# Batch 0's value copy and query/key duplication handed from the vector engine to the scalar engine, with the last norm roots interleaved

A Trainium2 kernel in raw Bass, reviewed for correctness before it was run.

## The reference

~~~python
import numpy as np
import jax
import jax.numpy as jnp
def _softmax(x, axis=-1):
    return jax.nn.softmax(x, axis=axis)
def _gelu(x):
    return jax.nn.gelu(x, approximate=True)
def _silu(x):
    return jax.nn.silu(x)
def _sigmoid(x):
    return jax.nn.sigmoid(x)
def _layernorm(x, axis=-1, eps=1e-05):
    m = jnp.mean(x, axis=axis, keepdims=True)
    v = jnp.var(x, axis=axis, keepdims=True)
    return (x - m) / jnp.sqrt(v + eps)
def _scatter_add(tgt, idx, src, axis=0):
    return tgt.at[idx].add(src)
def _segment_sum(src, seg, n):
    return jax.ops.segment_sum(src, seg, n)
kernel_name = 'mk_prb_d1_jaxref_r8_c9dc63'
def setup_inputs(seed: int=0):
    np.random.seed(seed)
    _w = jnp.asarray
    def _L0_attn_setup():
        import jax, jax.numpy as jnp
        import numpy as np
        HEADS = 16
        SCALE = 8.0
        EPS = 1e-12
        def _l2norm(t):
            n = jnp.sqrt(jnp.sum(t * t, axis=-1, keepdims=True))
            return t / jnp.maximum(n, EPS)
        key = jax.random.key(seed)
        k0, k1, k2, k3, k4 = jax.random.split(key, 5)
        b, n, d = (1, 512, 128)
        w_scale = 1.0 / np.sqrt(d)
        return {'x': jax.random.normal(k0, (b, n, d), dtype=jnp.float32), 'Wq': jax.random.normal(k1, (d, d), dtype=jnp.float32) * w_scale, 'Wk': jax.random.normal(k2, (d, d), dtype=jnp.float32) * w_scale, 'Wv': jax.random.normal(k3, (d, d), dtype=jnp.float32) * w_scale, 'Wo': jax.random.normal(k4, (d, d), dtype=jnp.float32) * w_scale}
    _L0_attn_in = _L0_attn_setup()
    def _L0_ffn_setup():
        import jax, jax.numpy as jnp
        import numpy as np
        B, S, H, M, E, K = (4, 256, 128, 512, 8, 2)
        key = jax.random.key(seed)
        ks = jax.random.split(key, 6)
        x = jax.random.normal(ks[0], (B, S, H), dtype=jnp.float32)
        Wr = jax.random.normal(ks[1], (E, H), dtype=jnp.float32) * (1.0 / np.sqrt(H))
        W1 = jax.random.normal(ks[2], (E, M, H), dtype=jnp.float32) * np.sqrt(2.0 / (H + M))
        b1 = jax.random.normal(ks[3], (E, M), dtype=jnp.float32) * 1e-06
        W2 = jax.random.normal(ks[4], (E, H, M), dtype=jnp.float32) * np.sqrt(2.0 / (H + M))
        b2 = jax.random.normal(ks[5], (E, H), dtype=jnp.float32) * 1e-06
        return {'x': x, 'Wr': Wr, 'W1': W1, 'b1': b1, 'W2': W2, 'b2': b2}
    _L0_ffn_in = _L0_ffn_setup()
    _d = {'L0_attn_x': _L0_attn_in['x'], 'L0_attn_Wq': _L0_attn_in['Wq'], 'L0_attn_Wk': _L0_attn_in['Wk'], 'L0_attn_Wv': _L0_attn_in['Wv'], 'L0_attn_Wo': _L0_attn_in['Wo'], 'L0_ffn_Wr': _L0_ffn_in['Wr'], 'L0_ffn_W1': _L0_ffn_in['W1'], 'L0_ffn_b1': _L0_ffn_in['b1'], 'L0_ffn_W2': _L0_ffn_in['W2'], 'L0_ffn_b2': _L0_ffn_in['b2']}
    _x0 = _d['L0_attn_x']
    _d['L0_attn_x'] = jax.random.normal(jax.random.fold_in(jax.random.key(seed), 1), (16, 512, 128), dtype=_x0.dtype)
    del _x0
    return _d
def reference(L0_attn_x, L0_attn_Wq, L0_attn_Wk, L0_attn_Wv, L0_attn_Wo, L0_ffn_Wr, L0_ffn_W1, L0_ffn_b1, L0_ffn_W2, L0_ffn_b2):
    def _L0_attn_ref(x, Wq, Wk, Wv, Wo):
        import jax, jax.numpy as jnp
        import numpy as np
        HEADS = 16
        SCALE = 8.0
        EPS = 1e-12
        def _l2norm(t):
            n = jnp.sqrt(jnp.sum(t * t, axis=-1, keepdims=True))
            return t / jnp.maximum(n, EPS)
        b, n, d = x.shape
        h = HEADS
        dh = d // h
        def proj(W):
            y = jnp.einsum('bnd,df->bnf', x, W)
            return y.reshape(b, n, h, dh).transpose(0, 2, 1, 3)
        q, k, v = (proj(Wq), proj(Wk), proj(Wv))
        q = _l2norm(q)
        k = _l2norm(k)
        sim = jnp.einsum('bhid,bhjd->bhij', q, k) * SCALE
        mask_value = -jnp.finfo(sim.dtype).max
        causal = jnp.triu(jnp.ones((n, n), dtype=bool), 1)
        sim = jnp.where(causal, mask_value, sim)
        attn = jax.nn.softmax(sim, axis=-1)
        o = jnp.einsum('bhij,bhjd->bhid', attn, v)
        o = o.transpose(0, 2, 1, 3).reshape(b, n, d)
        return jnp.einsum('bnf,fd->bnd', o, Wo)
    def _L0_ffn_ref(x, Wr, W1, b1, W2, b2):
        import jax, jax.numpy as jnp
        import numpy as np
        B, S, H, M, E, K = (4, 256, 128, 512, 8, 2)
        logits = jnp.einsum('bsh,eh->bse', x, Wr)
        probs = jax.nn.softmax(logits, axis=-1)
        top_v, top_i = jax.lax.top_k(probs, K)
        top_v = top_v / jnp.sum(top_v, axis=-1, keepdims=True)
        out = jnp.zeros_like(x)
        for e in range(E):
            w_e = jnp.sum(jnp.where(top_i == e, top_v, 0.0), axis=-1)
            h = jnp.einsum('bsh,mh->bsm', x, W1[e]) + b1[e]
            h = jax.nn.gelu(h, approximate=False)
            y = jnp.einsum('bsm,hm->bsh', h, W2[e]) + b2[e]
            out = out + y * w_e[..., None]
        return out
    x = L0_attn_x
    xn = _layernorm(x, axis=-1)
    x = x + _L0_attn_ref(xn, L0_attn_Wq, L0_attn_Wk, L0_attn_Wv, L0_attn_Wo) + _L0_ffn_ref(xn, L0_ffn_Wr, L0_ffn_W1, L0_ffn_b1, L0_ffn_W2, L0_ffn_b2)
    return x
_drawn_inputs = setup_inputs
def setup_inputs(seed=0):
    import zlib
    import numpy as np
    out = dict(_drawn_inputs(seed))
    spreads = {}
    factors = {}
    for name, (base, spread) in spreads.items():
        noise = np.random.default_rng([zlib.crc32(name.encode()), seed]).standard_normal(out[name].shape)
        drawn = base * np.exp(spread * noise) if base else spread * noise
        out[name] = jnp.asarray(drawn.astype(out[name].dtype))
    for name, factor in factors.items():
        out[name] = (out[name] * factor).astype(out[name].dtype)
    return out
~~~

## The kernel before

This version passed the check below.

Parts that the change does not touch are left out, as marked.

~~~python
from contextlib import ExitStack
import concourse.bass as bass
from concourse import mybir
P = 128
ALU = mybir.AluOpType
ACT = mybir.ActivationFunctionType
AX = mybir.AxisListType
F32 = mybir.dt.float32
F16 = mybir.dt.float16
I32 = mybir.dt.int32
U16 = mybir.dt.uint16
def build(nc, x, Wq, Wk, Wv, Wo, Wr, W1, b1, W2_, b2, out):
    NB, N, D = x.shape
    E, M, _ = W1.shape
    H, DH = 16, D // 16
    TB = N // P
    T = NB * TB
    QH, NQ = 4, H // 4
    MC = M // P
    HP = P // 2
    TOPK = 2
    FJ = 2
    FT = FJ * P
    FSH = FT.bit_length() - 1
    FFN_TILES = (TOPK * NB * N + E * (FT - 1)) // FT
    SLOTS = FFN_TILES * FT
    HALF = NB // 2
    EARLY = (TOPK * HALF * N - E * (FT - 1) + FT - 1) // FT
    COVER = (TOPK * HALF * N + E * (FT - 1)) // FT
    RETURN0 = COVER + 2
    BACK0 = RETURN0 + 4
    MOVES = TB * TOPK
    MORE = MOVES + 1
    SENT = MOVES + MORE * (HALF - 1)
    LEAD = 4
    SCALE, NORM_EPS, LN_EPS = 8.0, 1e-12, 1e-5
    UP = 64.0
    NQK = 2 * H
    WV0, WEND = E + 2 * D, E + 3 * D
    B1C, W2C, B2C = M, M + MC, 2 * M + MC
    WX = B2C + D
    ST = 4 * TB
    SELECT = 11
    UN, UW = 12, 3 * N
    KEPT = [0, 1, 2, 3, 4, 5, 6, 2, 3, 4, 5, 6]
    TILE_AT = (0, 3, 1, 2)
    CHUNK = E * FT // P
    FULL = {1: [(0, HP, HP, N - HP), (3, 0, N - HP, HP)], 2: [(1, P + HP, P + HP, N - P - HP), (2, 0, 2 * P + HP, P + HP)]}
    MASK_AT = {1: 0, 2: P}
    PIECES = ["p0 p1 0A12", "p2 p3 0B12", "0A13 0B10 0A11", "0B13 0B11 0A10", "0B21 0A22 0B22", "0A23 0B20 0B23",
              "0A21 0A20 1A12", "1B13 1B12 1B10", "1A11 1A10 1A13", "1B11 1A21 1A20", "1B21 1B22 1B20", "1A22 1B23 1A23"]
    WHERE = {piece: (u, j) for u, unit in enumerate(PIECES) for j, piece in enumerate(unit.split())}
    CHUNKS = ["0p", "0A1", "0B1", "0B2", "0A2", "1p", "1A1", "1B1", "1B2", "1A2"]
    CN = len(CHUNKS)
# ... lines 55 to 57 left out
    LAST_USE = [max(c for c in range(CN) if u in units_of(CHUNKS[c])) for u in range(UN)]
    MASKS = []
# ... lines 60 to 62 left out
    MASKED = [sum(len(m) for m in MASKS[:u + 1]) for u in range(UN)]
    MN = MASKED[-1]
    WV_PARTS = [(0, 0, QH), (QH * DH, 2 * QH, QH)]
# ... lines 66 to 70 left out
    VW = 2 * DH + 2
    with ExitStack() as ctx:
        def sb(name, shape, dt=F32):
            return ctx.enter_context(nc.sbuf_tensor(name, shape, dt))
        def sem(name):
            return ctx.enter_context(nc.semaphore(name))
# ... lines 77 to 80 left out
        def dram(name, shape, dt=F32):
            return nc.dram_tensor(name, shape, dt).ap()
# ... lines 83 to 177 left out
        psum = ctx.enter_context(nc.psum_tensor("psum", [P, 8, 512], F32))
# ... lines 179 to 214 left out
        def at(i, n=1):
            return slice(i, i + n) if isinstance(i, int) else bass.ds(i, n)
        def tile_of(b, i):
            return i if known(b, 0) else TILE_AT[i]
        def batch_rows(t, b):
            return t.rearrange("b (t p) d -> p (b t) d", p=P)[:, at(TB * b, TB), :]
        def batch_cols(b):
            return xn_cols.rearrange("b d n -> d b n")[:, at(b), :].rearrange("d b n -> d (b n)")
        def tile_rows(t, k):
            return t.rearrange("(u p) d -> p u d", p=P)[:, at(FJ * k, FJ), :]
        def stage_a(eng, step):
            for i in range(4):
# ... lines 227 to 257 left out
        def _(sp):
# ... lines 259 to 318 left out
            def turn_qk(b, i, par):
                t = tile_of(b, i)
                tiles, units = counted_by(sp, TB * b + i + 1), counted_by(sp, UN * (b - 1))
                sp.wait_ge(made, 1)
                sp.wait_ge(dup_done, tiles)
                if some(b - 1):
                    sp.wait_ge(scored, units)
                sp.wait_ge(made, 1)
                to = qks[:, par].rearrange("p s q n -> p (s q) n")[:, :, t * P:(t + 1) * P]
                sp.dma_start_transpose(to, dup[:, t].rearrange("p s h c -> p (s h c)")).then_inc(qk_turned[t], 16)
            for t in range(TB):
                turn_qk(0, t, 0)
            sp.wait_ge(norms_ready, NB)
            load_rows(0, 0)
            load_rows(1, 1)
# ... lines 334 to 355 left out
            def body(b, par, second=False, last=False):
                if not last:
                    for t in range(TB):
                        if not second:
                            rows_due(b, t)
                        if t == TB - 1 and known(b, HALF - 1):
                            first_tiles()
                        turn_qk(b + 1, t, 1 - par)
# ... lines 364 to 367 left out
                else:
                    if not known(b, HALF):
                        count = counted_by(sp, MOVES * (b - 1))
                        sp.wait_ge(made, 1)
                        sp.wait_ge(combined, count)
                        store_out(b - HALF - 1)
# ... lines 374 to 377 left out
            def between():
                load_tile(2, 0)
                def step(k, s):
                    if isinstance(k, int) and k + 3 == EARLY:
                        for j in range(2):
                            sp.wait_ge(moved[j], 8 * MOVES * NB)
# ... lines 384 to 387 left out
                    if known(k, 3):
                        load_xt(HALF + 1)
                    if isinstance(k, int) and k < 4:
                        load_acc(T // 2 + T // 8 * k, T // 8)
                    if isinstance(k, int) and k in (0, 3, 6, 9, 13, 16):
                        m = HALF + 2 + (0, 3, 6, 9, 13, 16).index(k)
                        load_rows(m, m % 2)
# ... lines 395 to 413 left out
        def _(pool):
# ... lines 415 to 424 left out
            pool.memset(weight[:], 1.0)
            pool.memset(ones[:], 1.0).then_inc(made, 1)
            pool.wait_ge(made, 1)
            for m in (identf, identh):
                pool.affine_select(out=m[:], in_=m[:], compare_op=ALU.is_equal, fill=0.0, base=0,
# ... lines 430 to 432 left out
            pool.affine_select(out=barred[:], in_=barred[:], compare_op=ALU.is_ge, fill=-60000.0, base=HP,
                               pattern=[[1, HP]], channel_multiplier=-1).then_inc(made, 1)
            pool.affine_select(out=my_expert[:], in_=my_expert[:], compare_op=ALU.is_ge, fill=0.0, base=0,
                               pattern=[[-P // E, E]], channel_multiplier=1).then_inc(blank_made, 1)
# ... lines 437 to 446 left out
            pool.affine_select(out=my_expert[:], in_=my_expert[:], compare_op=ALU.is_gt, fill=0.0, base=P // E,
                               pattern=[[P // E, E]], channel_multiplier=-1)
            pool.memset(cnt[:], 0.0).then_inc(made, 1)
            pool.memset(blank, 0.0).then_inc(blank_made, 1)
            pool.wait_ge(residue_ready, 2)
# ... lines 452 to 457 left out
            def sum_squares(i, par):
# ... lines 459 to 461 left out
                for s in range(2):
                    b = 2 * i + s
                    src = sq[:, par, s].rearrange("p t (h d) -> p t h d", d=DH)
                    count = counted_by(pool, TB * (b + 1))
                    pool.wait_ge(made, 1)
                    pool.wait_ge(sq_ready, count)
                    if some(b):
                        count = counted_by(pool, b)
                        pool.wait_ge(ss_ready, count)
                    pool.tensor_tensor(half_sums, src[:, :, :, 0:4], src[:, :, :, 4:8], ALU.add).then_inc(halves, 1)
                    pool.wait_ge(halves, 2 * b + 1)
# ... lines 473 to 475 left out
                    if some(b - 1):
                        pool.wait_ge(norms_ready, b - 1)
                    pool.tensor_tensor(sums[:, s], quarter_sums[:, :, :, 0], quarter_sums[:, :, :, 1], ALU.add)\
                        .then_inc(ss_ready, 1)
            def step(i, par, j):
                if not known(i, 0):
# ... lines 482 to 499 left out
            def move(m, j, o, back, early=False):
                if o == 0:
# ... lines 502 to 504 left out
                    if back:
                        pool.tensor_copy(idx[:, j], slots[:, at(TB * m, TB), :]).then_inc(idx_ready, 1)
                        count = counted_by(pool, m + 1)
                        pool.wait_ge(made, 1)
                        pool.wait_ge(idx_ready, count)
                        count = counted_by(pool, MOVES * (m - 1))
                        pool.wait_ge(made, 1)
                        if some(count):
                            pool.wait_ge(combined, count)
# ... lines 514 to 522 left out
            def exps_done(count):
                count = counted_by(pool, count)
                pool.wait_ge(made, 1)
                pool.wait_ge(exp_done, count)
            def mask(b, k):
# ... lines 528 to 534 left out
            SENDS = (0, 1, 3, 4, 5, 6, 8, 9, 11)
            BACKS = (0, 1, 3, 4, 6, 7, 9, 10)
# ... lines 537 to 540 left out
            def body(b, par, second=False, last=False):
# ... lines 542 to 544 left out
                for k in range(UN):
                    mask(b, k)
                    if known(b, 0) and k == 1:
                        pad_last_tiles()
                    if known(b, 0) and k == 5:
                        pool.wait_ge(routed, 1)
                        pool.wait_ge(padded, 16)
                    if not second and not known(b, 0):
                        send(b, k)
                        continue
# ... lines 555 to 561 left out
            def at_tile(k, phase):
                if phase == 0:
                    if some(k - 1):
                        count = counted_by(pool, k - 1)
                        pool.wait_ge(made, 1)
                        pool.wait_ge(y_done, count)
                elif phase == 3:
                    count = counted_by(pool, MC * (k + 1))
                    pool.wait_ge(made, 1)
                    pool.wait_ge(gelu_done, count)
                else:
                    count = counted_by(pool, 2 * k + phase)
                    pool.wait_ge(made, 1)
                    pool.wait_ge(hid_done, count)
            def paced(m, j, k, back):
# ... lines 577 to 582 left out
                    tile, phase = beats[o]
                    if some(k + tile + 1):
                        at_tile(k + tile, phase)
                    move(m, j, o, back, early=back)
            def between():
                for piece in range(SENT, MOVES * NB):
                    beats = (0, 0), (0, 2), (0, 3), (1, 1), (1, 3), (2, 0), (2, 2)
                    at_beat = piece - SENT - LEAD
                    if some(at_beat + 1):
                        tile, phase = beats[at_beat % 7]
                        at_tile(3 * (at_beat // 7) + tile, phase)
                    move(piece // MOVES, piece // MOVES % 2, piece % MOVES, False)
                for s in range(2):
                    pool.wait_ge(y_out[s], 16 * ((COVER + 1 - s) // 2))
                for j in range(2):
                    paced(j, j, RETURN0 + 3 * j, True)
                with pool.Fori(1, HALF // 2) as i:
                    for j in range(2):
                        paced(2 * i + j, j, 7 * i + 3 * j + RETURN0, True)
            attention(pool, body, between, each=True)
        @block.scalar
        def _(act):
            def deviation(i):
                for s in range(2):
                    act.wait_ge(mv_ready, 2 * i + s + 1)
                    act.activation(std[:, s], mv[:, s, :, 1], ACT.Sqrt).then_inc(std_ready, 1)
            def part_rows(i, s):
                act.wait_ge(xn_ready, 2 * i + s + 1)
                if some(16 * i):
                    act.wait_ge(rows_out[s], 16 * i)
                act.copy(split[:, s], whole[:, s]).then_inc(split_done, 1)
            def squares(i, par, s):
                for t in range(TB):
                    tile = TB * (2 * i + s) + t
                    if t == 0 and some(2 * i + s - 3):
                        act.wait_ge(ss_ready, 2 * i + s - 3)
                    act.wait_ge(joint_done, tile + 1)
                    act.activation(sq[:, par, s, t, :], psum[:, 2 + t, E:WV0], ACT.Square)
                    act.copy(logits[:, at(tile), :], psum[:, 2 + t, 0:E].rearrange("p (a e) -> p a e", a=1))\
                        .then_inc(sq_ready, 1)
            def roots(i):
                for s in range(2):
                    act.wait_ge(ss_ready, 2 * i + s + 1)
                    act.activation(norms[:, at(TB * (2 * i + s), TB), :], sums[:, s], ACT.Sqrt, scale=1.0 / UP ** 2)\
                        .then_inc(norms_ready, 1)
            def step(i, par, j):
                for s in range(2):
                    act.wait_ge(tr_done, 2 * i + s + 1)
                    if some(16 * j):
                        act.wait_ge(cols_out[par][s], 16 * j)
                        act.wait_ge(joint_done, TB * (2 * i + s - 3))
                    act.copy(xts[:, par, s], psum[:, s, :]).then_inc(xts_ready, 1)
                part_rows(i, 0)
                if not (known(i, 0) or known(i, 1) or known(i, 2)):
                    roots(i - 3)
                if not known(i, 0):
                    squares(i - 1, 1 - par, 0)
                if not known(i, NB // 2 - 1):
                    deviation(i + 1)
                part_rows(i, 1)
                if not known(i, 0):
                    squares(i - 1, 1 - par, 1)
                for k in range(2):
                    act.wait_ge(wtr_done, 2 * i + k + 1)
                    w = wexp[:, at(i), k * W2C:k * W2C + M]
                    act.copy(w, psum[:, 6 + k, :].rearrange("p (a m) -> p a m", a=1)).then_inc(wt_ready, 1)
            deviation(0)
            stage_a(act, step)
            roots(NB // 2 - 3)
            for s in range(2):
                squares(NB // 2 - 1, 1, s)
            for i in range(NB // 2 - 2, NB // 2):
                roots(i)
            def body(b, par, second=False, last=False):
                for k in range(UN):
                    act.wait_ge(scored, UN * b + k + 1)
                    sharing = [u for u in range(UN) if KEPT[u] == KEPT[k]]
                    if sharing[0] < k:
                        act.wait_ge(weighed, CN * b + LAST_USE[sharing[0]] + 1)
                    elif not known(b, 0):
                        act.wait_ge(weighed, CN * (b - 1) + LAST_USE[sharing[-1]] + 1)
                    act.activation(prob[:, KEPT[k], :], score[k % 2], ACT.Exp, scale=SCALE / UP ** 2)\
                        .then_inc(exp_done, 1)
            def gelus(k, s):
                for c in range(MC):
                    if c % 2 == 0:
                        act.wait_ge(hid_done, 2 * k + c // 2 + 1)
                    if c == 0:
                        if some(k - 1):
                            act.wait_ge(y_done, k - 1)
                    act.activation(hs[:, s, c, :], psum[:, 2 * s + c // 2, (c % 2) * FT:(c % 2 + 1) * FT],
                                   ACT.Gelu, bias=ws[:, s, B1C + c:B1C + c + 1]).then_inc(gelu_done, 1)
            def between():
                act.wait_ge(selected, T // ST)
                act.activation(gapx[:, 0, :], gap[:], ACT.Exp).then_inc(gap_exp, 1)
                expert_tiles(act, gelus)
            attention(act, body, between)
        @block.tensor
        def _(pe):
            pe.wait_ge(made, 2)
            def joint(i, par):
                for s in range(2):
                    pe.wait_ge(xts_ready, 2 * i + s + 1)
                    for t in range(TB):
                        tile = TB * (2 * i + s) + t
                        if some(tile - TB + 1):
                            pe.wait_ge(sq_ready, tile - TB + 1)
                        pe.matmul(psum[:, 2 + t, 0:WV0], xts[:, par, s, t * P:(t + 1) * P], wall[:, 0:WV0],
                                  start=True, stop=True).then_inc(joint_done, 1)
            def step(i, par, j):
                for s in range(2):
                    pe.wait_ge(xn_ready, 2 * i + s + 1)
                    if some(2 * i + s - 1):
                        pe.wait_ge(xts_ready, 2 * i + s - 1)
                    for t in range(TB):
                        mm = pe.transpose(psum[:, s, t * P:(t + 1) * P], xns[:, s, t, :], identf[:])
                    mm.then_inc(tr_done, 1)
                if known(i, 1):
# ... lines 701 to 706 left out
                for c in range(MC):
                    mm = pe.transpose(psum[:, 6, c * P:(c + 1) * P], w1n[:, c, :], identf[:])
                mm.then_inc(wtr_done, 1)
                for c in range(MC):
                    mm = pe.transpose(psum[:, 7, c * P:(c + 1) * P], w2n[:, c * P:(c + 1) * P], identf[:])
                mm.then_inc(wtr_done, 1)
            stage_a(pe, step)
            def project(b, i):
# ... lines 715 to 717 left out
                if not known(b, 0):
                    if i == 0 and known(b, 1):
                        pe.wait_ge(ranks_read, 1)
                    if i == 0 and some(b - 2):
                        pe.wait_ge(added, b - 2)
                    pe.wait_ge(proj_evac, TB * b + i)
                bank = psum[:, t, :] if known(b, 0) else psum[:, 7, :]
                pe.matmul(bank[:, 0:3 * D], xt[:, t * P:(t + 1) * P], wall[:, E:WEND], start=True, stop=True)\
                    .then_inc(proj_done, 1)
            pairs = [v[:, i].rearrange("p (m j) x -> p m (j x)", j=2) for i in range(2)]
            def queries(ap, kt, first, cols):
                ap = ap[:, first:first + cols]
                return ap.rearrange("p (a c) -> p a c", c=HP)[:, ::-1, :] if kt == 2 else ap
            def scores(b, par, k):
                n = UN * b + k
# ... lines 733 to 761 left out
            def weigh(b, par, c):
                chunk = CHUNKS[c]
                o = int(chunk[0])
                if c == 0:
                    pe.wait_ge(proj_evac, TB * (b + 1))
                    if known(b, 0):
                        pe.wait_ge(counts_read, 1)
                if c in (0, 5) and some(2 * b + o):
                    pe.wait_ge(o_evac, 2 * b + o)
                if chunk[1] == "p":
# ... lines 772 to 781 left out
                else:
                    pe.wait_ge(masked, MN * b + MASKED[max(units_of(chunk))])
                    for i in range(2):
                        kt, col, first, cols = FULL[int(chunk[2])][i]
                        for g in range(QH):
                            u, j = WHERE[f"{chunk}{g}"]
                            odd = (DH + 1) * (chunk[1] == "B")
                            mm = pe.matmul(queries(ps_o[32 * g:32 * g + VW], kt, first, cols),
                                           pairs[par][:, kt * H // 2 + QH * o + g, odd:odd + VW],
                                           prob[:, KEPT[u], j * N + col:j * N + col + cols],
                                           start=False, stop=(c in (4, CN - 1) and i == 1),
                                           skip_group_check=True)
                mm.then_inc(weighed, 1)
            def out_project(b, projected):
                pe.wait_ge(ot_ready, b + 1)
                pe.wait_ge(proj_evac, projected)
                for t in range(TB):
                    mm = pe.matmul(ps_out[:, t * D:(t + 1) * D], ot[:, t * P:(t + 1) * P], wo[:],
# ... lines 800 to 810 left out
            pe.wait_ge(wt_ready, 2 * (NB // 2))
            pe.transpose(psum[:, 5, 0:E * MC], b1n[:], identf[0:E * MC, 0:E * MC]).then_inc(btr_done, 1)
            pe.wait_ge(bt_ready, 1)
            pe.wait_ge(proj_evac, TB)
            scores(0, 0, 0)
            pe.wait_ge(selected, T // ST)
# ... lines 817 to 856 left out
            def body(b, par, second=False, last=False):
# ... lines 858 to 861 left out
                if known(b, 0):
                    first_batch()
                    return
                for k in range(UN):
                    scores(b, par, k)
                    if k == 1 and not last:
                        project(b + 1, 0)
                    elif k == 2 and not fresh:
                        weigh(b - 1, 1 - par, 8)
                    elif k == 3:
# ... lines 872 to 883 left out
                    elif k == 7:
                        if not last:
                            project(b + 1, 3)
                        weigh(b, par, 3)
                    elif k == 8 and known(b, 1):
                        pe.wait_ge(pick_ready, 1)
                        pe.wait_ge(proj_evac, TB * (b + 2))
                        pe.matmul(ps_pick, pick[:], identh[:, 0:FFN_TILES], start=True, stop=True).then_inc(picked, 1)
                    elif k == 9:
# ... lines 893 to 902 left out
            def between():
                for c in range(8, CN):
                    weigh(HALF - 1, 1, c)
                def hidden(k, s):
# ... lines 907 to 910 left out
                    for c in range(MC):
                        mm = pe.matmul(psum[:, 2 * s + c // 2, (c % 2) * FT:(c % 2 + 1) * FT],
                                       ws[:, s, c * P:(c + 1) * P], xgt[:, s, :], start=True, stop=True)
                        if c % 2:
                            mm.then_inc(hid_done, 1)
                def outputs(k, s):
# ... lines 917 to 920 left out
                    for j in range(FJ):
                        for c in range(MC):
                            mm = pe.matmul(psum[:, 4 + s, j * D:(j + 1) * D], hs[:, s, c, j * P:(j + 1) * P],
                                           ws[:, s, W2C + c * D:W2C + (c + 1) * D],
                                           start=(c == 0), stop=(c == MC - 1))
# ... lines 926 to 943 left out
        def _(dve):
            back_t = back[:].rearrange("p (a e) -> p a e", a=1).broadcast_to([P, ST, E])
            def by_expert(ap):
                return ap.rearrange("p (t a) -> p t a", a=1).broadcast_to([P, ST, E])
            def select(h, c):
                tiles = at(ST * h, ST)
                src = spent[:] if c else logits[:, tiles, :]
                k = SELECT * h + 6 * c
                if c == 0:
                    count = counted_by(dve, ST * (h + 1))
                    dve.wait_ge(made, 1)
                    dve.wait_ge(sq_ready, count)
                    if some(h):
# ... lines 957 to 975 left out
            def statistics(i, par, j):
# ... lines 977 to 983 left out
                for s in range(2):
                    count = counted_by(dve, 2 * i + s + 1)
                    dve.wait_ge(made, 1)
                    dve.wait_ge(stats, count)
                    if some(2 * i + s - 1):
# ... lines 989 to 1008 left out
                    for t in range(TB):
                        ins = dve.tensor_scalar(xns[:, s, t, :], xs[:, par, s, t, :], mv[:, s, t, 0:1],
                                                rstd[:, s, t:t + 1], ALU.subtract, ALU.mult)
                    ins.then_inc(xn_ready, 1)
            def step(i, par, j):
                normalise(i, par)
                if not known(i, NB // 2 - 1):
                    statistics(i + 1, 1 - par, j + par)
                if known(i, 3):
                    dve.wait_ge(made, 3)
                if par == 1 and not known(i, 1):
                    select(j - 1, 0)
                if par == 0 and not (known(i, 0) or known(i, 2)):
                    select(j - 2, 1)
            statistics(0, 0, 0)
            dve.wait_ge(made, 2)
            dve.tensor_reduce(mark[:, 0, :], identf[:].rearrange("p (j e) -> p e j", e=E), AX.X, ALU.add)\
                .then_inc(residue_ready, 1)
            dve.wait_ge(residue_ready, 1)
            dve.tensor_copy(residue[:], mark[:, 0, :]).then_inc(residue_ready, 1)
            stage_a(dve, step)
            steps = NB
            def next_step():
                nonlocal steps
                steps += 1
                return steps
            def scale_of(b, to):
                if some(TB * b) and not (isinstance(b, int) and b > HALF):
                    dve.wait_ge(qn_done, TB * b)
                dve.tensor_scalar(to, norms[:, at(TB * b, TB), :], NORM_EPS / UP, None, ALU.max).then_inc(rn_done, 1)
                dve.wait_ge(rn_done, 2 * b + 1)
                dve.reciprocal(to, to).then_inc(rn_done, 1)
            def unload(b, par, i, late=False):
                tile, t = TB * b + i, tile_of(b, i)
                if i == 0:
                    dve.wait_ge(rn_done, 2 * NB if late else 2 * b + 2)
                dve.wait_ge(proj_done, tile + 1)
                if some(tile):
                    dve.wait_ge(lo_done, tile)
                bank = psum[:, t, :] if known(b, 0) else psum[:, 7, :]
                scale = norms[:, at(TB * b + t), :].rearrange("p t (h a) -> p (t h) a", a=1) if late else \
                    rnb[:, t, :].rearrange("p (h a) -> p h a", a=1)
                scale = scale.broadcast_to([P, NQK, DH])
                dve.tensor_tensor(qn[:], bank[:, 0:2 * D].rearrange("p (h d) -> p h d", d=DH), scale, ALU.mult)\
                    .then_inc(qn_done, 1)
                if some(CN * (b - 2)):
                    dve.wait_ge(weighed, CN * (b - 2) + (CN - 1 if t in (0, 3) else CN))
                elif known(b, 2):
                    dve.wait_ge(weighed, CN - 1 if t in (0, 3) else CN)
                to = v[:, par, t * H:(t + 1) * H, 0:DH].rearrange("p (m j) d -> p j m d", j=2)
                dve.tensor_copy(to, bank[:, 2 * D:3 * D].rearrange("p (j m d) -> p j m d", j=2, d=DH)).then_inc(proj_evac, 1)
            def halve(b, i):
                tile, t = TB * b + i, tile_of(b, i)
                dve.wait_ge(qn_done, tile + 1)
                if some(b):
                    dve.wait_ge(qk_turned[t], 16 * b)
                whole_qk = qn[:].rearrange("p (s h) d -> p s h d", s=2)
                dve.tensor_copy(dup[:, t, :, :, 0:DH], whole_qk).then_inc(hi_done, 1)
                dve.wait_ge(hi_done, tile + 1)
                dve.tensor_tensor(dup[:, t, :, :, 3 * DH:4 * DH], whole_qk, dup[:, t, :, :, 0:DH], ALU.subtract)\
                    .then_inc(lo_done, 1)
                dve.wait_ge(lo_done, tile + 1)
                q_to = dup[:, t, 0].rearrange("p h (c d) -> p h c d", d=DH)
                k_to = dup[:, t, 1].rearrange("p h (c d) -> p h c d", d=DH)
                dve.tensor_copy(q_to[:, :, 1:3, :], q_to[:, :, ::-3, :])
                dve.tensor_copy(k_to[:, :, 1:3, :], k_to[:, :, ::3, :]).then_inc(dup_done, 1)
            def prepare(b, par, i, late=False):
                unload(b, par, i, late)
                halve(b, i)
            def share_values(b, par):
                if known(b, 0):
                    dve.wait_ge(vp_made, 3)
                dve.wait_ge(proj_evac, TB * (b + 1))
                first = v[0:HP, par].rearrange("p (m j) x -> p j m x", j=2)[:, 0, :, 0:DH]
                dve.tensor_copy(vp[0:HP, par, :, 0:DH], first)
                other = v[0:HP, par].rearrange("p (m j) x -> p j m x", j=2)[:, 1, :, 0:DH]
                dve.tensor_copy(vp[HP:P, par, :, DH + 1:2 * DH + 1], other).then_inc(vp_ready, 1)
            select(T // ST - 2, 1)
            dve.wait_ge(norms_ready, 1)
            scale_of(0, rnb[:])
            for t in range(TB):
                prepare(0, 0, t)
            dve.wait_ge(btr_done, 1)
            dve.tensor_copy(wexp[:, :, B1C:W2C], psum[:, 5, 0:E * MC].rearrange("p (e c) -> p e c", e=E))\
                .then_inc(bt_ready, 1)
            for c in range(TOPK):
                select(T // ST - 1, c)
            share_values(0, 0)
            dve.wait_ge(counted, 1)
            dve.tensor_copy(totals.rearrange("p c n -> p (c n)"), ps_o).then_inc(totals_read, 1)
            dve.wait_ge(counted, 2)
            def stepped(ins):
                ins.then_inc(r_step, 1)
                dve.wait_ge(r_step, next_step())
            stepped(dve.tensor_copy(counts[:], ps_o[:, 0:2 * E].rearrange("p (c e) -> p c e", c=2)))
            dve.sem_inc(counts_read, 1)
            dve.tensor_copy(cnti[:, 0], counts[:, 0])
            stepped(dve.tensor_scalar(cnti[:, 1:3], counts[:], float(FT - 1), None, ALU.add))
            stepped(dve.tensor_scalar(cnti[:], cnti[:], FSH, FSH, ALU.logical_shift_right, ALU.logical_shift_left))
            stepped(dve.tensor_copy(upto[:, 1:4], cnti[:]))
            sizes = cnt[:, 1, :, E:]
            stepped(dve.tensor_tensor(sizes, upto[:, 1:4], upto[:, 0:3], ALU.subtract))
            level, shift = 1, 1
            while shift < E:
                stepped(dve.tensor_tensor(cnt[:, level + 1, :, E:], cnt[:, level, :, E:],
                                          cnt[:, level, :, E - shift:2 * E - shift], ALU.add))
                level, shift = level + 1, 2 * shift
# ... lines 1116 to 1130 left out
            stepped(dve.tensor_tensor(last_end[:, 0], last_end[:, 0], my_expert[:], ALU.mult))
            with nc.allow_low_precision(reason="one number that isn't zero, and whole"):
                dve.tensor_reduce(pad_at[:], last_end[:, 0], AX.X, ALU.add).then_inc(pad_ready, 1)
            dve.wait_ge(placed, 1)
            dve.wait_ge(norms_ready, NB)
            ranks = ps_pc.rearrange("p (h t e) -> p h t e", h=2, e=E)
            ahead = logits[:].rearrange("p (h t) e -> p h t e", h=2)
            at_rank = place.rearrange("p (h t) e -> p h t e", h=2)
            def of_halves(ap):
                return ap.rearrange("p h (a e) -> p h a e", a=1).broadcast_to([P, 2, T // 2, E])
            dve.tensor_tensor(ahead, ranks, of_halves(upto[:, 1:3]), ALU.is_ge)
            stepped(dve.tensor_tensor(at_rank, ranks, of_halves(begins[:, 0:2]), ALU.add))
# ... lines 1143 to 1145 left out
            for c in range(TOPK):
                dve.tensor_tensor(mine, hot[:, c], place, ALU.mult).then_inc(r_step, 1)
                dve.wait_ge(r_step, next_step())
                with nc.allow_low_precision(reason="one number that isn't zero, and whole"):
                    dve.tensor_reduce(slots[:, :, c], mine, AX.X, ALU.add).then_inc(r_step, 1)
                dve.wait_ge(r_step, next_step())
# ... lines 1152 to 1190 left out
            def combine(m, j, part):
                for o in part:
                    c, t = o // TB, o % TB
                    if o == part[0]:
                        count = counted_by(dve, 8 * MOVES * (NB + m - j) + 16 * MOVES)
                        dve.wait_ge(made, 1)
                        dve.wait_ge(moved[j], count)
                    if c:
                        count = counted_by(dve, MOVES * m + o - TB + 1)
                        dve.wait_ge(made, 1)
                        dve.wait_ge(combined, count)
                    a = acc[:, at(TB * m + t), :]
# ... lines 1203 to 1205 left out
            def body(b, par, second=False, last=False):
# ... lines 1207 to 1234 left out
                if not known(b, 0):
                    add_attention(b - 1)
                if second and not known(b, HALF):
                    added_before = counted_by(dve, b)
                    dve.wait_ge(made, 1)
                    dve.wait_ge(added, added_before)
                    combine(b - 1, 1 - par, range(MOVES))
                if last:
                    combine(b, par, range(2))
            def between():
# ... lines 1245 to 1248 left out
                def copy_w1(k, s):
# ... lines 1250 to 1253 left out
                    dve.tensor_copy(ws[:, s:s + 1, 0:W2C], wexp[:, at(e), 0:W2C]).then_inc(w1_ready, 1)
                    return e
                def copy_w2(k, s, e):
                    if some(k - 1):
# ... lines 1258 to 1260 left out
                def copy_x(k, s):
                    landed = counted_by(dve, 8 * (k - s) + 16)
                    dve.wait_ge(made, 1)
                    dve.wait_ge(xg_in[s], landed)
                    if some(2 * (k - 1)):
                        dve.wait_ge(hid_done, 2 * (k - 1))
                    dve.tensor_copy(xgt_halves[:, s], xg[:, s]).then_inc(xgt_ready, 1)
                def copy_y(k, s):
# ... lines 1269 to 1271 left out
                    bias = ws[:, s:s + 1, B2C:WX].broadcast_to([P, FJ, D])
                    dve.tensor_tensor(ys[:, s], psum[:, 4 + s, 0:FT].rearrange("p (j d) -> p j d", j=FJ), bias, ALU.add)\
                        .then_inc(ys_ready, 1)
                def share_gates():
# ... lines 1276 to 1312 left out
                for k in range(2 * (BACK0 // 2), FFN_TILES):
                    step(k, k % 2)
                    if k in free[:NB - HALF - 1]:
                        m = HALF + 1 + free.index(k)
                        scale_of(m, norms[:, TB * m:TB * (m + 1), :])
                    if k in pieces:
                        m, part = pieces[k]
# ... lines 1320 to 1355 left out
_INS = ["L0_attn_x", "L0_attn_Wq", "L0_attn_Wk", "L0_attn_Wv", "L0_attn_Wo", "L0_ffn_Wr", "L0_ffn_W1", "L0_ffn_b1",
        "L0_ffn_W2", "L0_ffn_b2"]
def kernel(**inputs):
# ... lines 1359 to 1363 left out
    for name in _INS:
        a = _np.ascontiguousarray(inputs[name])
        arrays[f"in_{name}"] = a
        args.append(nc.dram_tensor(f"in_{name}", a.shape, mybir.dt.from_np(a.dtype), kind="ExternalInput").ap())
    shape = arrays["in_L0_attn_x"].shape
    args.append(nc.dram_tensor("out_0", shape, F32, kind="ExternalOutput").ap())
    build(nc, *args)
    r = _run(nc, [arrays], core_ids=[0])
    return r.results[0]["out_0"]
~~~

## The change

Before the attention loop starts, the vector engine evacuates batch 0's four projection tiles alone while the scalar engine has little to do. The change gives the scalar engine two parts of that work: copying the values out of PSUM into `v`, and filling the middle quarters of `dup`. The vector engine keeps the scaling and the high/low split. The last four square roots of the norms are issued one batch at a time, two of them between these tiles and two after them, so that batch 0's transposes can start sooner.

~~~diff
--- before.py
+++ after.py
@@ -624,8 +624,12 @@
                 for s in range(2):
                     act.wait_ge(ss_ready, 2 * i + s + 1)
                     act.activation(norms[:, at(TB * (2 * i + s), TB), :], sums[:, s], ACT.Sqrt, scale=1.0 / UP ** 2)\
                         .then_inc(norms_ready, 1)
+            def root(b):
+                act.wait_ge(ss_ready, b + 1)
+                act.activation(norms[:, TB * b:TB * (b + 1), :], sums[:, b % 2], ACT.Sqrt, scale=1.0 / UP ** 2)\
+                    .then_inc(norms_ready, 1)
             def step(i, par, j):
                 for s in range(2):
                     act.wait_ge(tr_done, 2 * i + s + 1)
                     if some(16 * j):
@@ -650,10 +654,24 @@
             stage_a(act, step)
             roots(NB // 2 - 3)
             for s in range(2):
                 squares(NB // 2 - 1, 1, s)
-            for i in range(NB // 2 - 2, NB // 2):
-                roots(i)
+            def share_first(t):
+                act.wait_ge(qn_done, t + 1)
+                to = v[:, 0, t * H:(t + 1) * H, 0:DH].rearrange("p (m j) d -> p j m d", j=2)
+                act.copy(to, psum[:, t, 2 * D:3 * D].rearrange("p (j m d) -> p j m d", j=2, d=DH)).then_inc(proj_evac, 1)
+                act.wait_ge(lo_done, t + 1)
+                q_to = dup[:, t, 0].rearrange("p h (c d) -> p h c d", d=DH)
+                k_to = dup[:, t, 1].rearrange("p h (c d) -> p h c d", d=DH)
+                act.copy(q_to[:, :, 1:3, :], q_to[:, :, ::-3, :])
+                act.copy(k_to[:, :, 1:3, :], k_to[:, :, ::3, :]).then_inc(dup_done, 1)
+            act.wait_ge(made, 3)
+            for t in range(TB):
+                share_first(t)
+                if t < 2:
+                    root(NB - 4 + t)
+            for b in range(NB - 2, NB):
+                root(b)
             def body(b, par, second=False, last=False):
                 for k in range(UN):
                     act.wait_ge(scored, UN * b + k + 1)
                     sharing = [u for u in range(UN) if KEPT[u] == KEPT[k]]
@@ -1050,8 +1068,10 @@
                     rnb[:, t, :].rearrange("p (h a) -> p h a", a=1)
                 scale = scale.broadcast_to([P, NQK, DH])
                 dve.tensor_tensor(qn[:], bank[:, 0:2 * D].rearrange("p (h d) -> p h d", d=DH), scale, ALU.mult)\
                     .then_inc(qn_done, 1)
+                if known(b, 0):
+                    return
                 if some(CN * (b - 2)):
                     dve.wait_ge(weighed, CN * (b - 2) + (CN - 1 if t in (0, 3) else CN))
                 elif known(b, 2):
                     dve.wait_ge(weighed, CN - 1 if t in (0, 3) else CN)
@@ -1066,8 +1086,12 @@
                 dve.tensor_copy(dup[:, t, :, :, 0:DH], whole_qk).then_inc(hi_done, 1)
                 dve.wait_ge(hi_done, tile + 1)
                 dve.tensor_tensor(dup[:, t, :, :, 3 * DH:4 * DH], whole_qk, dup[:, t, :, :, 0:DH], ALU.subtract)\
                     .then_inc(lo_done, 1)
+                if known(b, 0):
+                    return
+                if known(b, 1) and i == 0:
+                    dve.wait_ge(dup_done, TB)
                 dve.wait_ge(lo_done, tile + 1)
                 q_to = dup[:, t, 0].rearrange("p h (c d) -> p h c d", d=DH)
                 k_to = dup[:, t, 1].rearrange("p h (c d) -> p h c d", d=DH)
                 dve.tensor_copy(q_to[:, :, 1:3, :], q_to[:, :, ::-3, :])
~~~

## The check

The check is the build for the chip, then a run in the instruction-level simulator with its race detector on. The run must end, and the outputs must be finite and agree with the reference within bounds. The ways it can end:

A. it passes
B. a data race: two accesses to the same memory (SBUF, PSUM or DRAM) that nothing orders, a PSUM bank conflict among them
C. a semaphore race: a wait that different increments can meet, or an increment or clear that is not ordered with a wait and can change what the wait sees
D. deadlock or hang: instructions wait on each other for ever, whether the build finds the cycle, the simulator stops, or the run times out
E. NaN or inf turns up in an output or on the way
F. wrong values: finite, but they differ from the reference by more than the check allows
G. a read of memory that was never written or still holds another tile's data, or an access out of bounds
H. the build refuses the kernel: no space, an operand or instruction that the hardware rules do not allow, or a check of the builder such as low-precision accumulation
I. the chip stops the program with an error

## The review, before the run

**Ordering into the moved copies.** In `share_first(t)` the scalar engine waits for `qn_done` t+1 before it touches `v` or PSUM bank t. The old vector copy followed the same `qn` instruction with no further wait for b = 0: `some(CN * (b - 2))` and `known(b, 2)` are both false. So the new copy inherits everything that ordered the old one, including Pool's fills. `act.wait_ge(made, 3)` is extra cover.

The `dup` copies wait for `lo_done` t+1, the same condition the vector engine used. They read quarters 0 and 3 and write 1 and 2, so there is no overlap.

**PSUM banks.**
- The scalar engine reads bank t only after the vector engine's single read of it has finished.
- The vector engine then reads bank t+1, and later bank 5. PE's bias transpose also goes to bank 5.
- PE does not start `scores(0, 0, 0)` before `pe.wait_ge(proj_evac, TB)`, which now means four scalar-engine reads, each after its `qn` read. No two engines share a bank.

**Consumers.**
- `share_values(0, 0)` waits `proj_evac` 4 before reading `v`.
- `weigh(0, …)` waits `proj_evac` 4 at c = 0.
- `turn_qk(0, t, 0)` waits `dup_done` t+1. That increment sits on the second of two in-order scalar copies, as `sq_ready` already does.
- Batch 1 rewrites `dup[:, t]` only after `qk_turned[t]` reaches 16, so after the transpose that followed the scalar copy.
- `v[:, 0]` is rewritten in batch 2, after `weighed`.
- `qn` is never read by the scalar engine. Its reuse still waits `lo_done` of the previous tile.

**Semaphores with two writers.** `proj_evac` gets 4 from the scalar engine, then 5 onward from the vector engine. The vector engine has itself waited for 4 in `share_values`, and PE waits for 4 in `project(1, 0)`. `dup_done` gets 4, then 5 onward; the new `if known(b, 1) and i == 0: dve.wait_ge(dup_done, TB)` stands before the first vector increment. No wait can be met by a mixture. Totals stay at four per batch on both.

**Deadlock.** This is the place that deserves the least trust, since the last roots now stand behind vector-engine progress.
- After `roots(5)`, `norms_ready` is 12.
- Pool's sums for b = 12 and 13 need `norms_ready` 11 and 12, so `ss_ready` reaches 14 without further help.
- `root(12)` and `root(13)`, after tiles 0 and 1, need `ss_ready` 13 and 14: met.
- Pool's b = 14 needs 13 and b = 15 needs 14: met by those two roots. `root(14)` and `root(15)` need 15 and 16: met.
- Tile 0 on the vector engine needs `select(2, 1)`, `norms_ready` 1 and `proj_done`. Nothing shown there needs a root above b = 11.
- The vector engine waits for `norms_ready` NB only after all four `lo_done` increments. SP waits for it only after the four turns, which the four tiles release.
- `squares(7)` still runs before the first new wait, so the last `sq_ready` increments come as before.

**Indices.** `sums[:, b % 2]` matches s in b = 2i+s. `NB - 4 + t` for t < 2, then NB-2 and NB-1, covers 12 to 15 once each, in order. For b = 0 `tile_of` is the identity, so bank t and rows `t * H` agree with the old code. Pool overwrites a `sums` half only after the root two batches back.

**Operands and numerics.** Each new copy has three free dimensions at most. The `::-3` slice gives 3 then 0, as before. The Trainium skill's PSUM page allows ScalarE reads of PSUM; every write here goes to SBUF. Recopying `dup` within its own dtype is exact, and the value copy is the same float32 copy on another engine. The remaining risk is an access-pattern rule for a negative step on this engine, or a wait in lines not shown.

A 89%, B 3%, C 2%, D 2%, E 0.5%, F 1%, G 0.5%, H 1.5%, I 0.5%.

Forecast: A

## The result

The version passed the check. It also gave the right result on a Trainium2 chip.

## An earlier try

An earlier version of this change failed with a data race:

~~~text
PsumBankConflict: PSUM bank conflict (core 0): Activation READ(psum) and the earlier DVE READ(psum) both use PSUM bank 0, partitions 0-31, and nothing orders them: the earlier instruction is DVE instruction #268 and engine Activation is only synchronized with DVE instructions through #252. Two engines may not access one 2048-byte PSUM bank within the same 32-partition quadrant at the same time, reads included and whether or not their bytes overlap (here partitions 0-127 on DVE and 0-127 on Activation): the bank is one single-ported RAM per partition and the hardware does not arbitrate. On trn2 the NEFF runs to completion and NRT reports TRAINIUM_NC_ERROR_TYPE_PSUM_COLLISION (NRT_EXEC_COMPLETED_WITH_ERR, code 1004), a colliding read can return corrupted data and a colliding Activation or DVE write is mostly dropped; measured for every pairing of a PE write, an Activation read or write and a DVE read or write in one block, clean across quadrants and across banks. Order the two with a semaphore wait, or put them on different banks. (neuron-cc's scheduler fences such pairs, in a pass concourse does not run; Tile serializes the accesses to each PSUM bank.)
[cut]
~~~

From that version to this one:

~~~diff
--- before.py
+++ after.py
@@ -650,19 +650,19 @@
                     act.wait_ge(wtr_done, 2 * i + k + 1)
                     w = wexp[:, at(i), k * W2C:k * W2C + M]
                     act.copy(w, psum[:, 6 + k, :].rearrange("p (a m) -> p a m", a=1)).then_inc(wt_ready, 1)
             deviation(0)
             stage_a(act, step)
             roots(NB // 2 - 3)
             for s in range(2):
                 squares(NB // 2 - 1, 1, s)
             def share_first(t):
-                act.wait_ge(proj_done, t + 1)
+                act.wait_ge(qn_done, t + 1)
                 to = v[:, 0, t * H:(t + 1) * H, 0:DH].rearrange("p (m j) d -> p j m d", j=2)
                 act.copy(to, psum[:, t, 2 * D:3 * D].rearrange("p (j m d) -> p j m d", j=2, d=DH)).then_inc(proj_evac, 1)
                 act.wait_ge(lo_done, t + 1)
                 q_to = dup[:, t, 0].rearrange("p h (c d) -> p h c d", d=DH)
                 k_to = dup[:, t, 1].rearrange("p h (c d) -> p h c d", d=DH)
                 act.copy(q_to[:, :, 1:3, :], q_to[:, :, ::-3, :])
                 act.copy(k_to[:, :, 1:3, :], k_to[:, :, ::3, :]).then_inc(dup_done, 1)
             act.wait_ge(made, 3)
             for t in range(TB):
~~~

## Which parts matter

Each of these was run through the same check:

- the change without its part at lines 654 to 655 (from `for i in range(NB // 2 - 2, NB // 2):`) of the kernel before: deadlocked ("DeadlockException: Deadlock detected! / simulate(): machine quiescent with 17 timeline(s) still parked — deadlock: /   core 0 I-1065: parked on SemWait { wait: SyncWait { sync_type: semaphore, id: 165, ant_name: Some("exp_done"), wait_mode: sem_ge_imm, wait_value: Some(1), wait_reg: None }, receive_overhead_ns: 35 }")
- the change without its part at lines 1070 to 1070 (from `dve.wait_ge(lo_done, tile + 1)`) of the kernel before: failed with a data race ("RaceCondition: Single-core race (core 0) / WRITE(dup) without proper synchronization with prior op WRITE(dup) which is DVE instruction #271, but this WRITE is only synchronized with DVE instructions through #270. / Prior Instruction I-8472 : DVE TensorCopy wait:S[lo_done]>=1 out=[dt.float16@dup_set+8:[[4096, 128], [32, 16], [1, 16]]] in=[dt.float16@dup_set+24:[[4096, 128], [32, 16], [-24, 2], [1, 8]]] ")

## Why

**PSUM banks 0 to 3.** This place decided the earlier try.
- For batch 0 the bank is `psum[:, t, :]`. The vector engine reads columns `0:2 * D` for `qn`, and the scalar engine reads `2 * D:3 * D` for `v`.
- The columns are disjoint and both accesses are reads, yet the tool refused them: "reads included and whether or not their bytes overlap".
- The earlier try waited on `proj_done`, which says only that PE has written the bank. Both engines could then read it at once, and the tool named bank 0, which is tile 0's.
- `act.wait_ge(qn_done, t + 1)` fixes this, because `qn_done` is incremented by the vector instruction that reads bank t.
- With the early `return` in `unload`, that is the vector engine's only read of the bank there. For t < 3 its next projection read is of bank t+1.
- That line is the only difference between the try that raced and the version that passed. A wait for `qn_done` t would leave tile 0's value copy with no wait for the vector engine's read of bank 0. That variant is not run.

**One writer for the middle of `dup`.**
- For batch 0, `halve` must stop after the `lo_done` increment. The version without the part at line 1070 kept the vector copies beside the scalar ones and raced on `dup`.
- The prior write it names is a vector copy with `wait:S[lo_done]>=1`. The wait is `tile + 1`, so this is tile 0's query copy.
- The cut message does not print the later writer's engine. By the code it is `share_first(0)`, which waits for the same `lo_done` value and so is ordered only after the subtraction.

**The increments must move with the work.**
- The version without the part at lines 654 to 655 deadlocked. The vector engine had given up batch 0's `proj_evac` and `dup_done` increments, and nobody else made them.
- In code order, SP reaches `sp.wait_ge(dup_done, tiles)` in `turn_qk(0, 0, 0)`, and PE reaches `pe.wait_ge(proj_evac, TB)` before `scores(0, 0, 0)`. The vector code that would signal lies behind its two returns.
- The printed timeline is parked on `exp_done` 1, which is downstream: without scores there is no exponential.

**Two writers on one semaphore.**
- `proj_evac` takes four increments from the scalar engine, and then the vector engine's. `share_values(0, 0)` makes the vector engine wait for four before it goes on.
- For `dup_done` the change adds `dve.wait_ge(dup_done, TB)` before batch 1's first increment.
- Whether that wait is needed alone is not settled, because the run without line 1070's part removed the return along with it. The vector engine also waits `norms_ready` NB, which only `root(15)` completes, after all four `share_first` calls in scalar order. That may already order the two.

**The roots.**
- After `roots(5)`, `norms_ready` is 12. Pool's batches 12 and 13 need 11 and 12, so `root(12)` and `root(13)` can be met. Batches 14 and 15 need 13 and 14, which those two roots supply.
- The vector engine's wait for all NB roots stands after its four `lo_done` increments. Moved ahead of tile 0, it would wait for `root(15)`, which stands behind `share_first(0)`, which waits for `qn_done` 1: a cycle. That variant is not run.

**Not settled.** No run removes the early return in `unload` alone, or `act.wait_ge(made, 3)`, and no timing is shown.

## On a chip

The version gave the right result on a Trainium2 chip, so nothing the simulator left open showed in that run. The Trainium skill's "PSUM — Partial Sum Buffer" says the hardware neither arbitrates nor stalls on two engines in one bank and quadrant, so it is the order by `qn_done`, not the outcome of one run, that makes the bank reads safe. How often the chip was run, and under what load, is not shown.

## The review in hindsight

The forecast was right. The deciding step was "The scalar engine reads bank t only after the vector engine's single read of it has finished", together with the opening line that ties the scalar value copy to `qn_done` t+1. The earlier try shows that this order is needed.

One real weakness is the ranking. The text put the least trust in the deadlock through the roots, although the forecast gave B 3% and D 2%, and it closed the bank question in three short bullets. It did not say that the two reads use disjoint columns and would still collide, nor that `proj_done` would have been the natural wrong wait. The bank was the place where the code had actually failed.

What it said of the new `dup_done` wait was right; it did not add that the vector engine's wait for `norms_ready` NB may already give the same order, which no run settles. That does not change the verdict. The counts for the roots were sound. The doubt left about a negative step on the scalar engine was answered by the pass and the chip run.

## What to carry to other kernels

When part of a PSUM evacuation moves to a second engine, order the two readers against each other as well as after the matmul: two reads of disjoint columns in one bank and quadrant still conflict. Wait on the semaphore that the other engine's read itself increments. When work moves between engines, check both halves of the move: the old engine must stop writing, and every increment it gave up must be made by the new one. The runs with one half missing gave a data race and a deadlock.
